# A change to a kernel

A Trainium2 kernel in raw Bass. Each change is traced through the code before it is run; then its result is given, and at the end why.

## The inputs

The reference program's inputs, by name, type and shape:

~~~text
L0_attn_query: float32 [16, 256, 128]
L0_attn_key: float32 [2, 256, 128]
L0_attn_value: float32 [2, 256, 128]
L0_attn_in_proj_weight: float32 [384, 128]
L0_attn_out_proj_weight: float32 [128, 128]
L0_ffn_router_w: float32 [8, 128]
L0_ffn_expert_fc: float32 [8, 128, 512]
L0_ffn_expert_proj: float32 [8, 128, 512]
L1_attn_key_in: float32 [8, 256, 128]
L1_attn_value: float32 [8, 256, 128]
L1_attn_qkv_w: float32 [384, 128]
L1_attn_qkv_b: float32 [384]
L1_attn_off_w: float32 [32, 128]
L1_attn_lin2_w: float32 [1, 32]
L1_attn_lin2_b: float32 [1]
L1_ffn_gate_w: float32 [8, 128]
L1_ffn_ln_w: float32 [128]
L1_ffn_ln_b: float32 [128]
L1_ffn_fc1s: float32 [8, 512, 128]
L1_ffn_b1s: float32 [8, 512]
L1_ffn_fc2s: float32 [8, 128, 512]
L1_ffn_b2s: float32 [8, 128]
~~~

## The kernel

This version passes the check below. Parts that the changes do not touch are left out, as marked.

~~~python
import concourse.bass as bass
from concourse import mybir
from collections import namedtuple
from contextlib import ExitStack
f32 = mybir.dt.float32
bf16 = mybir.dt.bfloat16
f16 = mybir.dt.float16
i32 = mybir.dt.int32
ALU = mybir.AluOpType
ACT = mybir.ActivationFunctionType
AX = mybir.AxisListType
D = 128
T = 256
NTOK = 4096
NB = NTOK // T
NT = NTOK // 128
H0 = 16
DH0 = D // H0
BIG = 1e30
MINUS_ONE_TWICE = -1.0058441162109375
EPS = 1e-5
class Seq:
    def __init__(self, j, k):
        self.n = 2 * j + k
        self.half = j + k // 2
        self.p = k % 2
class Quad:
    def __init__(self, j, k):
        self.n = 4 * j + k
        self.four = j + k // 4
        self.q, self.p = k % 4, k % 2
def later(s, n=2):
    return not (isinstance(s.n, int) and s.n < n)
class Steps:
    def __init__(self, eng, sem, seq, total):
        self.eng, self.sem, self.base, self.total, self.done = eng, sem, seq.n * total, total, 0
    def __call__(self, ins):
        self.done += 1
        assert self.done <= self.total
        ins.then_inc(self.sem, 1)
        self.eng.wait_ge(self.sem, self.base + self.done)
E8 = 8
NS = NTOK // 128 + E8 - 1
def hold(A, eng):
    eng.sem_inc(A["held"], 1)
NT_EARLY = 2 * (NTOK // T - 2)
def rank_tokens(nc, pe, ps, ones, below, hot, hot_sb, done):
    mm = nc.tensor.matmul
    for t in range(NT):
        if t == 0:
            pe.wait_ge(hot_sb, 1)
        if t == NT_EARLY:
            pe.wait_ge(hot_sb, 2)
        n = NT - t
        src = hot[:, t, :].unsqueeze(1).broadcast_to([128, n, E8])
        mm(ps[:, t + 1:NT + 1, :], ones[:], src, start=(t == 0), stop=True, skip_group_check=True)
    mm(ps[:, 0:NT, :], below[:], hot[:], start=False, stop=True, skip_group_check=True).then_inc(done, 1)
def attention0(nc, A, x, xT_in, x1d, qkd, wqkvT, woT, wo_cols, routerT, logits, slot, tile_expert, source, preload, NB=NB):
    ctx = ExitStack()
    with ctx:
        def sb(name, shape, dt=f32):
            return ctx.enter_context(nc.sbuf_tensor("a0_" + name, shape, dt))
        def sem(name):
            A["a0_sems"].append(ctx.enter_context(nc.semaphore("a0_" + name)))
            return A["a0_sems"][-1]
        ident, identb = A["ident"], A["identb"]
        HP = H0 // 2
        NQ = 5
# ... lines 69 to 81 left out
        qs, ks = [s[:, 0] for s in stack], [s[:, 1] for s in stack]
# ... lines 83 to 94 left out
        psR = ctx.enter_context(nc.psum_tensor("a0_psR", [128, 6, 512], f32))
        psO = ctx.enter_context(nc.psum_tensor("a0_psO", [128, 512], f32))
        psM = ctx.enter_context(nc.psum_tensor("a0_psM", [128, 512], f32))
        CHUNKS = ((0, 1), (1, 5), (5, 8), (8, 12), (12, NB))
        chunk_of = [c for c, (lo, hi) in enumerate(CHUNKS) for _ in range(lo, hi)]
        w_in, r_in, wq_scaled, centred = sem("w_in"), sem("r_in"), sem("wq_scaled"), sem("centred")
        consts, filled, ks_set, qs_set, va_set = (sem(n) for n in ("consts", "filled", "ks_set", "qs_set", "va_set"))
# ... lines 102 to 131 left out
        def batch(b):
            return b if 0 <= b < NB else None
        def stages(i):
            return [batch(i + ahead) for ahead in (4, 1, 0, -1, -2)]
        def project_slot(i):
            return 6 if i == -1 else 0
        def max_unit(i, s):
            b = batch(i + 1 if s < 3 else i + 2)
            return None if b is None else (b, s + 5 if s < 3 else s - 3)
        STEPS = range(-4, NB + 2)
        taken = []
        for i in STEPS:
            for s in range(HP):
                if max_unit(i, s):
                    taken.append((a_max, max_unit(i, s)))
                if batch(i) is not None:
                    taken.append((probs, (i, s)))
        place = {(sem_.num, unit): n for n, (sem_, unit) in enumerate(taken)}
        def banks(reader, unit):
            return 2 * (place[reader.num, unit] % 3)
        def wait_banks_free(pe, reader, unit):
            n = place[reader.num, unit]
            if n >= 3:
                by, (b, u) = taken[n - 3]
                pe.wait_ge(by, HP * b + u + 1)
        PLANES = ((0, 3), (1, 4), (2, 5), (0, 4), (1, 5), (0, 5))
        def load_stacks(eng, b, slots):
            planes = qkd[b % 2].rearrange("c r f t -> (c r) f t").rearrange("k (g h) t -> g k (h t)", h=HP)
            for n in slots:
                qp, kp = PLANES[n]
                eng.dma_start(stack[b % NQ][n:128:8].rearrange("g c h t -> g c (h t)"), planes[:, qp:kp + 1:kp - qp, :]
                              ).then_inc(stack_in[b % NQ], 16)
        def load_row(eng, b, part, a, x):
            r = 64 * x + 62 + a
            eng.dma_start(qs[b % NQ][r:r + 1], part[b % 2][:, x, :]).then_inc(rows_in[b % NQ], 16)
        @block.sync
        def _(sp):
# ... lines 169 to 176 left out
            for i in STEPS:
                P, V, B, F, G = stages(i)
                if P is not None:
                    if P >= 2:
                        sp.wait_ge(stack_in[(P - 2) % NQ], 16 * 6 * ((P - 2) // NQ + 1))
                    sp.wait_ge(qk_high, P + 1)
                    sp.wait_ge(qk_low, P + 1)
# ... lines 184 to 202 left out
                if P is not None:
                    sp.wait_ge(hml_out[P % 2], 16 * (P // 2 + 1))
                    if P >= NQ:
                        sp.wait_ge(s_ps, HP * (P - NQ + 1))
                    else:
                        sp.wait_ge(ks_set, 1)
                        sp.wait_ge(qs_set, 1)
                    load_stacks(sp, P, range(6) if P >= 1 else range(0, 6, 2))
            for p in range(2):
                sp.wait_ge(x1_out[p], 16 * (NB // 2))
        @block.gpsimd
        def _(pool):
            g = nc.gpsimd
            for m in (ident, identb):
                g.memset(m[:], 0.0)
            g.memset(maskA[:], 0.0)
# ... lines 219 to 222 left out
            g.affine_select(out=maskA[:], in_=maskA[:], pattern=[[0, 2], [-1, 128]], compare_op=ALU.is_ge,
                            fill=-BIG, base=0, channel_multiplier=1)
            g.affine_select(out=ident[:], in_=ident[:], pattern=[[-1, 128]], compare_op=ALU.not_equal, fill=1.0,
                            base=0, channel_multiplier=1).then_inc(consts, 1)
            for q in range(NQ):
                ins = g.memset(ks[q][:].rearrange("p u t -> p (u t)").bitcast(f32), MINUS_ONE_TWICE)
            ins.then_inc(ks_set, 1)
            def causal(b, u):
                pool.wait_ge(probs, HP * b + u + 1)
                diagonal = pr[u][:].rearrange("p x (k e) q -> p (x k) e q", e=2)[:, :, 0, :]
                g.affine_select(out=diagonal, in_=diagonal, pattern=[[0, 4], [1, 128]], compare_op=ALU.is_ge,
                                fill=0.0, base=0, channel_multiplier=-1).then_inc(masked, 1)
            for i in STEPS:
                P, V, B, F, G = stages(i)
# ... lines 237 to 263 left out
                if i == -2:
# ... lines 265 to 267 left out
                    g.memset(A["zero"][:], 0.0)
                    g.memset(A["ones"][:], 1.0)
                    g.memset(A["onesb"][:], 1.0).then_inc(A["consts"], 1)
                    pool.wait_ge(A["consts"], 1)
                if i == -2:
                    for out, pattern, base_ in ((eid, [[0, NT], [1, E8]], -E8), (tid, [[1, NS], [0, E8]], 0),
# ... lines 274 to 277 left out
        @block.tensor
        def _(pe):
            mm = nc.tensor.matmul
            pe.wait_ge(wq_scaled, 1)
            def half(x, n):
                return slice(64 * x, 64 * x + n)
            def router_weights():
                pe.wait_ge(centred, 1)
                pe.wait_ge(r_in, 48)
                mm(psO[:, 0:8], centre[:], wr[:], start=True, stop=True).then_inc(pre_ps, 1)
                pe.wait_ge(pre_sb, 1)
                mm(psO[:, 8:16], wc[:], wrc[:], start=True, stop=True).then_inc(pre_ps, 1)
            def max_mask(b, u):
                if u == 0:
                    pe.wait_ge(consts, 1)
                    pe.wait_ge(stack_in[b % NQ], 16 * 6 * (b // NQ + 1))
                wait_banks_free(pe, a_max, (b, u))
                r = banks(a_max, (b, u))
                for x in range(2):
                    mm(psR[:, r + x, 128:384], identb[:], maskA[:], start=True, stop=True)
            def max_scores(b, u):
                r, q, k = banks(a_max, (b, u)), qs[b % NQ], ks[b % NQ]
                for x in range(2):
                    mm(psR[:, r + x, T:384], q[half(x, 62), u, 0:128], k[half(x, 62), u, 0:128], start=False, stop=True,
                       skip_group_check=True, tile_position=(64 * x, 0))
                for x in range(2):
                    last = mm(psR[:, r + x, 0:T], q[half(x, 62), u, 128:T], k[half(x, 62), u, :], start=False, stop=True,
                              skip_group_check=True, tile_position=(64 * x, 0))
                last.then_inc(a_ps, 1)
            def exp_scores(b, u):
                if u == 0:
                    pe.wait_ge(rows_in[b % NQ], 64 * (b // NQ + 1))
                wait_banks_free(pe, probs, (b, u))
                r, q, k = banks(probs, (b, u)), qs[b % NQ], ks[b % NQ]
                for x in range(2):
                    mm(psR[:, r + x, 0:T], k[half(x, 64), u, 0:128], q[half(x, 64), u, :], start=True, stop=True,
                       tile_position=(64 * x, 0))
                for x in range(2):
                    last = mm(psR[:, r + x, T:384], k[half(x, 64), u, 128:T], q[half(x, 64), u, 128:T], start=True, stop=True,
                              tile_position=(64 * x, 0))
                last.then_inc(s_ps, 1)
            def weigh_values(b, g, x):
                for c in range(4):
                    u = 4 * g + c
                    mm(psO[32 * c:32 * c + 32, 0:T], va[b % 3][:, u, 16 * x:16 * x + 32],
                       pr[u][:, x, 0:2, :].rearrange("p k q -> p (k q)"), start=(x == 0), stop=True,
                       skip_group_check=True, tile_position=(0, 32 * c))
                for c in range(4):
                    u = 4 * g + c
                    last = mm(psO[32 * c:32 * c + 32, 128:T], va[b % 3][:, HP + u, 16 * x:16 * x + 32], pr[u][:, x, 2, :],
                              start=False, stop=True, skip_group_check=True, tile_position=(0, 32 * c))
                if x == 1:
                    last.then_inc(pv_done, 1)
            def tr(out, in_):
                return nc.tensor.transpose(out, in_, ident[:])
            def o_transpose(b, g):
                pe.wait_ge(o_sb, 2 * b + g + 1)
                for t in range(2):
                    last = tr(psO[:, 128 * t:128 * t + 128], oT[:, 128 * t:128 * t + 128])
                last.then_inc(otr_ps, 1)
            def out_project(b, t):
                tokens = slice(128 * t, 128 * t + 128)
                o = psM[:, 256 * t:256 * t + D + 8]
                mm(o[:, D:D + 8], xT[:, T * b + 128 * t:T * b + 128 * t + 128], wrc[:], start=True, stop=True)
                return mm(o, onT[:, tokens], won[:], start=False, stop=True, skip_group_check=True)
            for i in STEPS:
                P, V, B, F, G = stages(i)
                for s in range(HP):
# ... lines 346 to 375 left out
                    if s == 3 and V is not None:
                        if P is not None:
                            pe.wait_ge(qk_rest, P + 1 if project_slot(i) == 0 else P)
                        else:
                            pe.wait_ge(y_sb, G + 1)
                            pe.wait_ge(lg_sb, G + 1)
# ... lines 382 to 392 left out
                    if s == 4 and F is not None:
                        pe.wait_ge(on_sb, 2 * F + 2)
                        for t in range(2):
                            last = tr(psO[:, 128 * t:128 * t + 128], on[:, t].rearrange("p g n d -> p (g n d)"))
                        last.then_inc(onT_ps, 1)
                    if s in (5, 6) and B is not None:
# ... lines 399 to 421 left out
            def stream(n):
                for _ in range(n):
                    mm(psR[:, 5, 0:128], ident[:], A["ones"][:], start=True, stop=True)
            rank_tokens(nc, pe, rank, A["onesb"], A["below"], hot, hot_sb, ranked)
            stream(12)
            pe.wait_ge(inner_sb, 1)
            for t in range(NT):
                if t % 8 == 0:
                    pe.wait_ge(inner_sb, t // 8 + 2)
                last = mm(psO[:, 0:NS], in_tile[:, :, t], numbered[:, :, t], start=(t == 0), stop=(t == NT - 1))
            last.then_inc(listed, 1)
        @block.scalar
        def _(act):
# ... lines 435 to 437 left out
            def router_weights():
                act.wait_ge(pre_ps, 1)
                a.copy(wrc[:], psO[:, 0:8]).then_inc(pre_sb, 1)
                act.wait_ge(pre_ps, 2)
                a.copy(won[:, D:D + 8], psO[:, 8:16]).then_inc(pre_sb, 1)
            def values(b, g):
                act.wait_ge(pv_done, 2 * b + g + 1)
                if 2 * b + g >= 1:
                    act.wait_ge(otr_ps, 2 * b + g)
                a.copy(oT[:], psO[:, 0:T]).then_inc(o_sb, 1)
            for i in STEPS:
                P, V, B, F, G = stages(i)
                for s in range(HP):
# ... lines 451 to 462 left out
                    if s == 4 and V is not None:
                        act.wait_ge(v_ps, V + 1)
                        if V >= 3:
                            act.wait_ge(pv_done, 2 * (V - 3) + 2)
                        else:
                            act.wait_ge(va_set, 2)
                        a.copy(va[V % 3][:].rearrange("p n (x r) -> p n x r", x=2)[:, :, :, 0:DH0].rearrange("p n x r -> p x n r"),
                               psM[:, 0:T].rearrange("p (x n d) -> p x n d", x=2, d=DH0)).then_inc(v_sb, 1)
                    if s == 5 and V is not None:
                        act.wait_ge(mT_ps, V + 1)
                        if V >= 2:
                            act.wait_ge(rows_in[(V - 2) % NQ], 64 * ((V - 2) // NQ + 1))
                        a.copy(mhi[V % 2][:].rearrange("r x q -> r (x q)"), psM[0:2 * HP, 0:T]).then_inc(mhi_sb, 1)
                        if V == 0:
# ... lines 477 to 482 left out
                    if s == 5 and F is not None:
                        act.wait_ge(onT_ps, F + 1)
                        if F >= 1:
                            act.wait_ge(y_ps, F)
                        a.copy(onT[:], psO[:, 0:T]).then_inc(onT_sb, 1)
                    if s == 7 and B is not None:
                        values(B, 0)
                    if B is not None:
# ... lines 491 to 494 left out
                        a.activation(pr[s][:, :, 0:3, :].rearrange("p x k q -> p x (k q)"), psR[:, r:r + 2, 0:384], ACT.Exp
                                     ).then_inc(probs, 1)
                    if s == 5 and G is not None:
                        act.wait_ge(nr_sb, G + 1)
# ... lines 499 to 507 left out
        def _(dve):
            v = nc.vector
            def normalise(b, g):
                dve.wait_ge(otr_ps, 2 * b + g + 1)
                o = psO[:, 0:T].rearrange("p (t n r) -> p t n r", t=2, r=16)
                v.reciprocal(rc[:], o[:, :, :, DH0]).then_inc(rc_sb, 1)
                dve.wait_ge(rc_sb, 2 * b + g + 1)
                if g == 0 and b >= 1:
                    dve.wait_ge(onT_ps, b)
                v.tensor_tensor(on[:, :, g], o[:, :, :, 0:DH0], rc[:].unsqueeze(3).broadcast_to([128, 2, 8, DH0]), ALU.mult
                                ).then_inc(on_sb, 1)
            def residual(b):
                dve.wait_ge(y_ps, b + 1)
                dve.wait_ge(x_in[4 * b // NB], 16)
                if b >= 1:
                    dve.wait_ge(x1_sb, b)
                o = psM[:].rearrange("p (t c) -> p t c", t=2)
                v.tensor_tensor(y[:], o[:, :, 0:D], xall[:, 2 * b:2 * b + 2, :], ALU.add).then_inc(y_sb, 1)
                v.tensor_copy(logits[:, 2 * b:2 * b + 2, :], o[:, :, D:D + 8]).then_inc(lg_sb, 1)
# ... lines 527 to 540 left out
            def link(ins):
                n[0] += 1
                ins.then_inc(step, 1)
                dve.wait_ge(step, n[0])
# ... lines 545 to 560 left out
            for i in STEPS:
                P, V, B, F, G = stages(i)
                if i == -4:
                    for q in range(NQ):
                        ins = v.memset(qs[q][:].rearrange("p u t -> p (u t)").bitcast(f32), 0.0)
                    ins.then_inc(qs_set, 1)
                    dve.wait_ge(consts, 1)
                    v.tensor_scalar(centre[:], ident[:], 1.0 / D, None, ALU.subtract).then_inc(centred, 1)
                for s in range(HP):
                    if s == 0 and G is not None:
# ... lines 571 to 588 left out
                    if s == 5 and V is not None:
                        dve.wait_ge(mhi_sb, V + 1)
                        if V >= 2:
                            dve.wait_ge(rows_in[(V - 2) % NQ], 64 * ((V - 2) // NQ + 1))
                        v.tensor_tensor(mlo[V % 2][:].rearrange("r x q -> r (x q)"), psM[0:2 * HP, 0:T],
                                        mhi[V % 2][:].rearrange("r x q -> r (x q)"), ALU.subtract).then_inc(mlo_sb, 1)
# ... lines 595 to 613 left out
            link(v.tensor_copy(tiles[:], cnt[:]))
            dve.wait_ge(A["consts"], 1)
            link(v.tensor_tensor_scan(ends[:], A["ones"][:, 0:E8], tiles[:], 0.0, ALU.mult, ALU.add))
            link(v.tensor_tensor(base[:, 0, :], ends[:], tiles[:], ALU.subtract))
# ... lines 618 to 638 left out
BITS, WAYS = 30, 3
ROUNDS = BITS // 2
SEG = 128 // E8
NM, NN, HALFTOK = 16, 32, NTOK // 2
CHUNK = 8
class ChoiceConstants:
    PARTS = 10
    def __init__(self, nc, sb, sem):
        self.nc = nc
        self.group, self.lead = sb("c_group", [128, 128], bf16), sb("c_lead", [128, E8])
        self.bits = sb("c_bits", [128, ROUNDS, WAYS], i32)
        self.first = sb("c_first", [128, 2 * E8 * NT])
        self.group8, self.place = sb("c_group8", [128, 128]), sb("c_place", [128, 8, 128], f16)
        self.iotam, self.iotan = sb("c_iotam", [128, NM, E8], f16), sb("c_iotan", [128, NN, E8], f16)
        self.token = sb("c_token", [128, NT // CHUNK, CHUNK // 2, NM * E8], f16)
        self.tokenf = sb("c_tokenf", [128, NT])
        self.filled, self.made = sem("c_filled"), sem("c_made")
# ... lines 656 to 701 left out
    def make_bits(self, pool):
        for c in range(ROUNDS):
            for j in range(WAYS):
                self.nc.gpsimd.memset(self.bits[:, c, j:j + 1], (j + 1) << (BITS - 2 - 2 * c))
def experts0(nc, A, x1d, ys, fc, pj, tile_expert, source, early, attend):
    ctx = ExitStack()
    with ctx:
        def sb(name, shape, dt=f32):
            return ctx.enter_context(nc.sbuf_tensor("e0_" + name, shape, dt))
        def sem(name):
            return ctx.enter_context(nc.semaphore("e0_" + name))
# ... lines 713 to 719 left out
        ROUNDS = (NS + 3) // 4
        TAIL = NS - 4 * (ROUNDS - 1)
# ... lines 722 to 730 left out
            def store(s):
                sp.wait_ge(y_sb, s.n + 1)
                sp.dma_start(yv[s.n], yt[s.q][:]).then_inc(y_out[s.q], 16)
# ... lines 734 to 743 left out
        def _(pool):
            for n in range(NS):
                if n >= 4:
                    pool.wait_ge(xT_ps, n - 3)
                pool.indirect_dma_start(xt[n % 4][:], None, x1d, bass.IndirectOffsetOnAxis(ap=source[:, n:n + 1], axis=0)
                                        ).then_inc(x_in[n % 4], 16)
            for s in A["a0_sems"]:
                pool.sem_clear(s)
            att.gpsimd(pool)
        @block.tensor
        def _(pe):
            mm = nc.tensor.matmul
            def transpose(s):
                pe.wait_ge(x_in[s.q], 16 * (s.four + 1))
                if later(s):
                    pe.wait_ge(xT_sb, s.n - 1)
                nc.tensor.transpose(psX[s.p][:, 0:128], xt[s.q][:], A["ident"][:]).then_inc(xT_ps, 1)
            def up(s):
                pe.wait_ge(xT_sb, s.n + 1)
                pe.wait_ge(w1_sb, s.n + 1)
                if later(s):
                    pe.wait_ge(relu_sb, s.n - 1)
                for c in range(4):
                    last = mm(psH[s.p][:, 128 * c:128 * c + 128], w1[s.q][:, 128 * c:128 * c + 128], xT[s.p][:],
                              start=True, stop=True)
                last.then_inc(h_ps, 1)
            pe.wait_ge(early, 32 * E8)
            def down(s):
                e = pe.value_load(tile_expert[0:1, bass.ds(s.n, 1)], min_val=0, max_val=E8 - 1)
                pe.wait_ge(h_sb, s.n + 1)
                if later(s):
                    pe.wait_ge(y_sb, s.n - 1)
                for c in range(4):
                    last = mm(psY[s.p][:, 0:D], hT[s.p][:, c, :], pj[:, bass.ds(e, 1), c, :].rearrange("p o d -> p (o d)"),
                              start=(c == 0), stop=(c == 3))
                last.then_inc(y_ps, 1)
# ... lines 780 to 782 left out
            def round(j):
                for k in range(4):
                    transpose(Quad(j, k + 2))
                    up(Quad(j, k + 1))
                    down(Quad(j, k))
# ... lines 788 to 799 left out
            def copy_x(s):
                act.wait_ge(xT_ps, s.n + 1)
                if later(s):
                    act.wait_ge(h_ps, s.n - 1)
                nc.scalar.copy(xT[s.p][:], psX[s.p][:, 0:128]).then_inc(xT_sb, 1)
            def relu(s):
                act.wait_ge(h_ps, s.n + 1)
                if later(s):
                    act.wait_ge(h_sb, s.n - 1)
                nc.scalar.activation(hr[s.p][:], psH[s.p][:], ACT.Relu).then_inc(relu_sb, 1)
            def out(s):
                act.wait_ge(y_ps, s.n + 1)
                if later(s, 4):
                    act.wait_ge(y_out[s.q], 16 * s.four)
                nc.scalar.copy(yt[s.q][:], psY[s.p][:, 0:D]).then_inc(y_sb, 1)
# ... lines 815 to 817 left out
            def round(j):
                for k in range(4):
                    copy_x(Quad(j, k + 2))
                    relu(Quad(j, k + 1))
                    out(Quad(j, k))
# ... lines 823 to 834 left out
            def weights(s):
                e = dve.value_load(tile_expert[0:1, bass.ds(s.n, 1)], min_val=0, max_val=E8 - 1)
                if later(s, 4):
                    dve.wait_ge(h_ps, s.n - 3)
                nc.vector.tensor_copy(w1[s.q][:], fc[:, bass.ds(e, 1), :].rearrange("p o f -> p (o f)")).then_inc(w1_sb, 1)
            def square(s):
                dve.wait_ge(relu_sb, s.n + 1)
                if later(s):
                    dve.wait_ge(y_ps, s.n - 1)
                r = hr[s.p][:]
                nc.vector.tensor_tensor(hT[s.p][:].rearrange("p c t -> p (c t)"), r, r, ALU.mult).then_inc(h_sb, 1)
# ... lines 846 to 848 left out
            def round(j):
                for k in range(4):
                    weights(Quad(j, k + 2))
                    square(Quad(j, k))
# ... lines 853 to 863 left out
WINDOWS = [4, 16, 64, 32]
FAR = 1e9
W1 = T + 128
def attention1(nc, A, x1d, ys, slot, wqkvT, qkvb_col, qkvb_row, off, lin2T, lin2b, gateT, x3d, acc, logits,
               choice, choose,
               ctx, y_out, y_out_times, y_sb, NB=NB):
    def sb(name, shape, dt=f32):
        return ctx.enter_context(nc.sbuf_tensor("a1_" + name, shape, dt))
    def sem(name):
        return ctx.enter_context(nc.semaphore("a1_" + name))
    ident = A["ident"]
    DG = D + E8
    wqk = sb("wqk", [D, 2 * D])
    wvg = sb("wvg", [D, DG])
    PH = DH1 + E8
# ... lines 879 to 916 left out
    x3 = [sb(f"x3{p}", [128, 2, D]) for p in range(2)]
    psS = A["banks"][:, 0:H1]
    psO, psM, psP, psZ = (A["banks"][:, H1 + n] for n in range(4))
    ZC = 400
    SUMS = 192
    w_in, filled, consts, consts_dve, bias_sb, idg_zero = (
        sem(n) for n in "w_in filled consts consts_dve bias_sb idg_zero".split())
    pre_ps, pre_sb = sem("pre_ps"), sem("pre_sb")
    x1_in = [sem(f"x1_in{p}") for p in range(2)]
    y_in = [sem(f"y_in{p}") for p in range(2)]
    x3_out = [sem(f"x3_out{p}") for p in range(2)]
    (z_sb, n_step, var2, r2_step, rstd2, x2_sb, x2b_sb, x2T_ps, r2T_sb, qk_ps, qk_sb, v_ps, v_sb, th_sb, dx_step, mask_sb,
     a_ps, a_max, nm_sb, nmT_ps, nmT_sb, s_ps, probs, pv_done, on_sb, rc_sb, og_sb, gsum_sb, otr_ps, y3_sb, gl_sb, n3_step, var3, r3_step,
     rstd3, lg_step, lg_sb, x3_sb) = (
        sem(n) for n in "z_sb n_step var2 r2_step rstd2 x2_sb x2b_sb x2T_ps r2T_sb qk_ps qk_sb v_ps v_sb th_sb dx_step mask_sb "
        "a_ps a_max nm_sb nmT_ps nmT_sb s_ps probs pv_done on_sb rc_sb og_sb gsum_sb otr_ps y3_sb gl_sb n3_step var3 r3_step "
        "rstd3 lg_step lg_sb x3_sb".split())
    half = T // 2
    def stages(i):
        return [b if 0 <= b < NB else None for b in (i + 5, i + 4, i + 3, i + 2, i + 2, i + 1, i, i - 1, i - 2)]
    STEPS = range(-5, NB + 2)
    chosen = choose(ctx, lg_sb)
    x1v = x1d.rearrange("(b t p) d -> b p t d", t=2, p=128)
    def weights(sp, n):
        for dst, src in ((wqk[:], wqkvT[:, 0:2 * D]), (wvg[:, 0:D], wqkvT[:, 2 * D:]), (bcol[:], qkvb_col), (wof[:], off),
                         (wl[:], lin2T), (wg[:], gateT), (vb[:, 0, :], qkvb_row.broadcast_to([128, D])),
                         (nb[:], lin2b.broadcast_to([128, 1])))[2 * n:2 * n + 2]:
            sp.dma_start(dst, src).then_inc(w_in, 16)
        if n >= 2:
            sp.dma_start(x1t[n - 2][:], x1v[n - 2]).then_inc(x1_in[n - 2], 16)
    def sync(sp):
        accv = acc.rearrange("(b t p) d -> b p t d", t=2, p=128)
        x3v = x3d.rearrange("(b t p) d -> b p t d", t=2, p=128)
        for i in STEPS:
            L, N, P, V, K, M, E, F, X = stages(i)
# ... lines 952 to 964 left out
    def gpsimd(pool):
        g = nc.gpsimd
        def load(b):
            if b >= 2:
                pool.wait_ge(z_sb, b - 1)
            for t in range(2):
                pool.indirect_dma_start(yg[b % 2][:, t, :], None, ys, bass.IndirectOffsetOnAxis(
                    ap=slot[:, 2 * b + t:2 * b + t + 1], axis=0)).then_inc(y_in[b % 2], 16)
# ... lines 973 to 982 left out
        g.affine_select(out=dif[:, T:W1], in_=dif[:, T:W1], pattern=[[1, 128]], compare_op=ALU.is_ge, fill=FAR,
                        base=0, channel_multiplier=-1).then_inc(consts, 1)
        choice.make_bits(pool)
        for q in range(4):
# ... lines 987 to 989 left out
        def scale_and_shift(ve, mv, rs, nr, step, b, done):
            g.tensor_tensor(rs, ve, A["mhalf"][:, 0:2], ALU.pow).then_inc(step, 1)
            pool.wait_ge(step, b + 1)
            for t in range(2):
                ins = g.tensor_scalar(nr[:, t, :], mv[:, t, 0:1], -1.0, rs[:, t, :], ALU.mult, ALU.mult)
            ins.then_inc(done, 1)
        def norm_rows(b):
            pool.wait_ge(var2, b + 1)
            if b >= 1:
                pool.wait_ge(x2_sb, b)
            scale_and_shift(ve[:], mv[:], rs[:], nr[:], r2_step, b, rstd2)
        for i in STEPS:
            L, N, P, V, K, M, E, F, X = stages(i)
# ... lines 1003 to 1009 left out
                pool.wait_ge(x1_in[N % 2], 16 * (N // 2 + 1))
                pool.wait_ge(y_in[N % 2], 32 * (N // 2 + 1))
                pool.wait_ge(x2_sb, N - 1)
                g.tensor_tensor(z[N % 2][:], x1t[N % 2][:], yg[N % 2][:], ALU.add).then_inc(z_sb, 1)
            if N is not None and i < 0:
                norm_rows(N)
            if L is not None and L >= 2:
                load(L)
            if P is not None and i >= 0:
                if i == 0:
                    pool.wait_ge(w_in, 16 * 8)
                pool.wait_ge(x2_sb, P + 1)
                if P >= 5:
                    pool.wait_ge(y3_sb, P - 4)
                g.tensor_tensor(x2b[P % 5][:], x2[P % 2][:], vb[:].broadcast_to([128, 2, D]), ALU.add).then_inc(x2b_sb, 1)
            if X is not None:
                if X == 0:
                    pool.wait_ge(pre_sb, 3)
                pool.wait_ge(gl_sb, X + 1)
                g.tensor_tensor(gl[X % 2][:], gl[X % 2][:], vbg[:].broadcast_to([128, 2, E8]), ALU.add).then_inc(lg_step, 1)
                pool.wait_ge(lg_step, X + 1)
                g.tensor_tensor(logits[:, 2 * X:2 * X + 2, :], gl[X % 2][:], roots[:, 2 * X:2 * X + 2, :].broadcast_to([128, 2, E8]), ALU.mult
                                ).then_inc(lg_sb, 1)
            if N is not None and i >= 0:
                norm_rows(N)
            if 0 <= i - 2 < choice.PARTS:
                choice.make(pool, i - 2)
        chosen.gpsimd(pool)
    def tensor(pe):
        mm = nc.tensor.matmul
        def unread(n):
            for _ in range(n):
                mm(psO[:, 0:128], ident[:], A["ones"][:], start=True, stop=True)
        pe.wait_ge(w_in, 16 * 8)
        mm(psZ[:, 0:1], wof[:], wl[:], start=True, stop=True, tile_position=(0, 0)).then_inc(pre_ps, 1)
        pe.wait_ge(consts_dve, 1)
        mm(psZ[:, 8:16], centre[:], wg[:], start=True, stop=True).then_inc(pre_ps, 1)
        pe.wait_ge(pre_sb, 2)
        mm(psZ[:, 16:24], bcol[:, 2:3].broadcast_to([128, 128]), wgc[:], start=True, stop=True).then_inc(pre_ps, 1)
        pe.wait_ge(y_sb, NS)
        unread(36)
        pe.wait_ge(pre_sb, 3)
        def rows(h):
            return slice(32 * h, 32 * h + 32)
        def scores_for_max(b):
            pe.wait_ge(mask_sb, b + 1)
            pe.wait_ge(qk_sb, b + 1)
            q, k = qT[b % 4], kT[b % 4]
            for h in range(H1):
                if h % 2 == 0 and b >= 2:
                    pe.wait_ge(probs, 2 * (b - 2) + h // 2 + 1)
                mm(psS[:, h, 0:W1], far[:], mk[b % 3][:, h, :], start=True, stop=True)
            for h in range(H1):
                mm(psS[:, h, T:W1], q[rows(h), 128:T], k[rows(h), 128:T], start=False, stop=True,
                   skip_group_check=True, tile_position=(32 * h, 0))
            for h in range(H1):
                last = mm(psS[:, h, 0:T], q[rows(h), 0:128], k[rows(h), :], start=False, stop=True,
                          skip_group_check=True, tile_position=(32 * h, 0))
            last.then_inc(a_ps, 1)
        def scores(b):
            q, k, m = qT[b % 4], kT[b % 4], nmT[b % 2]
            for h in range(H1):
                if h % 2 == 0:
                    if b + 1 < NB:
                        pe.wait_ge(a_max, 2 * (b + 1) + h // 2 + 1)
                    else:
                        pe.wait_ge(probs, 2 * (b - 1) + h // 2 + 1)
                for c in range(3):
                    cols = slice(128 * c, 128 * c + 128)
                    mm(psS[:, h, cols], mk[b % 3][:, h, cols], far[:], start=(c == 0), stop=True, skip_group_check=True)
            pe.wait_ge(nmT_sb, b + 1)
# ... lines 1081 to 1093 left out
        def weigh_values(b):
            pe.wait_ge(v_sb, b + 1)
            pe.wait_ge(probs, 2 * b + 2)
            if b >= 1:
                pe.wait_ge(on_sb, b)
            p = pr[b % 2]
            for h in range(H1):
                mm(psO[rows(h), 0:T], va[b % 5][:, 1, rows(h)], p[:, h, 128:W1], start=True, stop=True,
                   tile_position=(0, 32 * h))
            for h in range(H1):
                mm(psO[rows(h), 0:128], va[b % 5][:, 0, rows(h)], p[:, h, 0:128], start=False, stop=True,
                   skip_group_check=True, tile_position=(0, 32 * h))
            for h in range(H1):
                mm(psO[rows(h), T:2 * T], A["ones"][:, 0:32], p[:, h, 128:W1], start=False, stop=True,
                   skip_group_check=True, tile_position=(0, 32 * h))
            for h in range(H1):
                last = mm(psO[rows(h), T:T + 128], A["ones"][:, 0:32], p[:, h, 0:128], start=False, stop=True,
                          skip_group_check=True, tile_position=(0, 32 * h))
            last.then_inc(pv_done, 1)
        for i in STEPS:
            L, N, P, V, K, M, E, F, X = stages(i)
            if M is not None:
                scores_for_max(M)
            if V is not None:
                pe.wait_ge(qk_sb, V + 1)
                for t in range(2):
                    mm(psP[:, DG * t:DG * t + DG], x2T[:, 128 * t:128 * t + 128], wvg[:], start=True, stop=True)
                for t in range(2):
                    last = mm(psP[:, ZC + t:ZC + t + 1], r2T[:, 128 * t:128 * t + 128], weff[:], start=True, stop=True)
                last.then_inc(v_ps, 1)
                if V <= 1:
                    unread(3)
            if F is not None:
                weigh_values(F)
            if P is not None:
                pe.wait_ge(x2_sb, P + 1)
                if P >= 1:
                    pe.wait_ge(th_sb, P)
                for t in range(2):
                    last = nc.tensor.transpose(psP[:, 128 * t:128 * t + 128], x2[P % 2][:, t, :], ident[:])
                last.then_inc(x2T_ps, 1)
                if P <= 2:
                    unread(3)
            if E is not None:
                scores(E)
            if P is not None:
                pe.wait_ge(r2T_sb, P + 1)
                for c in range(2):
                    last = mm(psP[:, T * c:T * c + T], wqk[:, D * c:D * c + D], x2T[:], start=True, stop=True)
                last.then_inc(qk_ps, 1)
                if P == 0:
                    unread(3)
            if F is not None:
                pe.wait_ge(on_sb, F + 1)
                if F >= 1:
                    pe.wait_ge(og_sb, F)
                for t in range(2):
                    mm(psM[:, T * t + SUMS:T * t + SUMS + H1], oT[:, T + 128 * t:T + 128 * t + 128], pick[:], start=True, stop=True)
                for t in range(2):
                    last = mm(psM[:, T * t:T * t + H1 * PH], oT[:, 128 * t:128 * t + 128], idg[:].rearrange("p h c -> p (h c)"),
                              start=True, stop=True)
                last.then_inc(otr_ps, 1)
            if M is not None:
                pe.wait_ge(nm_sb, M + 1)
                if M >= 1:
                    pe.wait_ge(nmT_sb, M)
                nc.tensor.transpose(psZ[:, 0:128], nm[M % 2][:].rearrange("p h s -> p (h s)"), ident[:]).then_inc(nmT_ps, 1)
        chosen.tensor(pe)
    def scalar(act):
# ... lines 1163 to 1176 left out
        for i in STEPS:
            L, N, P, V, K, M, E, F, X = stages(i)
            if V is not None:
# ... lines 1180 to 1183 left out
                if V >= 2:
                    act.wait_ge(dx_step, V - 1)
                out = psP[:, 0:2 * DG].rearrange("p (t c) -> p t c", t=2)
                a.copy(va[V % 5][:], out[:, :, 0:D]).then_inc(v_sb, 1)
                a.copy(xg[V % 5][:], out[:, :, D:DG])
                a.activation(th[V % 2][:, :, 0], psP[:, ZC:ZC + 2], ACT.Tanh, bias=nbh[:], scale=0.5).then_inc(th_sb, 1)
            if P is not None:
                act.wait_ge(x2T_ps, P + 1)
                a.copy(x2T[:], psP[:, 0:T])
                a.activation(r2T[:], psP[:, 0:T], ACT.Relu).then_inc(r2T_sb, 1)
            if F is not None:
                act.wait_ge(pv_done, F + 1)
                if F >= 1:
                    act.wait_ge(otr_ps, F)
                a.copy(oT[:], psO[:]).then_inc(on_sb, 1)
            if E is not None:
                act.wait_ge(s_ps, E + 1)
                if E >= 2:
                    act.wait_ge(pv_done, E - 1)
                for j in range(2):
                    a.activation(pr[E % 2][:, 2 * j:2 * j + 2, :], psS[:, 2 * j:2 * j + 2, 0:W1], ACT.Exp).then_inc(probs, 1)
            if X is not None:
                act.wait_ge(rstd3, X + 1)
# ... lines 1207 to 1212 left out
            if P is not None:
                act.wait_ge(qk_ps, P + 1)
                if P >= 4:
                    act.wait_ge(s_ps, P - 3)
                a.activation(qT[P % 4][:], psP[:, 0:T], ACT.Identity, bias=bq8[:], scale=2.0 * T ** -0.5)
                a.activation(kT[P % 4][:], psP[:, T:2 * T], ACT.Identity, bias=bcol[:, 1:2]).then_inc(qk_sb, 1)
            if M is not None:
                act.wait_ge(nmT_ps, M + 1)
# ... lines 1221 to 1233 left out
    def vector(dve):
        v = nc.vector
        v.tensor_scalar(centre[:], ident[:], 1.0 / D, None, ALU.subtract)
        v.tensor_scalar(far[:], ident[:], -BIG, None, ALU.mult)
        v.memset(idg[:], 0.0).then_inc(idg_zero, 1)
        v.tensor_copy(pick[:], ident[:, 0:128:32])
        dve.wait_ge(idg_zero, 1)
        v.tensor_copy(idg[:, :, 0:DH1], ident[:].rearrange("p (h c) -> p h c", h=H1))
        v.tensor_reduce(lead[0][:], ident[:, 0:128:32], AX.X, ALU.add)
        v.tensor_reduce(lead[1][:], ident[:, 2:128:32], AX.X, ALU.add).then_inc(consts_dve, 1)
        dve.wait_ge(consts_dve, 1)
        for t in range(2):
            ins = v.tensor_scalar(minus[t][:], A["onesb"][:], lead[t][:], -1.0, ALU.mult, ALU.mult)
        ins.then_inc(consts_dve, 1)
        def norm(b, src, st, mv, ve, step, var):
            for t in range(2):
                ins = v.bn_stats(st[:, t, :], src[:, t, :])
            ins.then_inc(step, 1)
            dve.wait_ge(step, 2 * b + 1)
            for t in range(2):
                ins = v.bn_aggr(mv[:, t, :], st[:, t, :])
            ins.then_inc(step, 1)
            dve.wait_ge(step, 2 * b + 2)
            v.tensor_scalar(ve, mv[:, :, 1:2], EPS, None, ALU.add).then_inc(var, 1)
        dve.wait_ge(consts, 1)
        for i in STEPS:
            L, N, P, V, K, M, E, F, X = stages(i)
# ... lines 1261 to 1325 left out
CAP = NTOK // E8
F1 = 4 * D
def choose1(nc, A, logits, scored, ids, w1, w2, fc1T, fc2T, w_in, choice, ctx, scores_sb):
    f16 = mybir.dt.float16
    NC = NT // CHUNK
    def sb(name, shape, dt=f32):
        return ctx.enter_context(nc.sbuf_tensor("c1_" + name, shape, dt))
    def sem(name):
        return ctx.enter_context(nc.semaphore("c1_" + name))
# ... lines 1335 to 1366 left out
    def weights(sp, e):
        sp.dma_start(w1[:, e], fc1T[e]).then_inc(w_in, 16)
        sp.dma_start(w2[:, e], fc2T[e]).then_inc(w_in, 16)
    def sync(sp):
        sp.wait_ge(rows_sb, 1)
        sp.dma_start(scored.rearrange("(t p) e -> p t e", p=128), rows[:]).then_inc(pb_out, 16)
        sp.wait_ge(pb_out, 16)
    def gpsimd(pool):
        g = nc.gpsimd
        g.tensor_tensor(var[:], A["roots"][:], A["roots"][:], ALU.mult).then_inc(var_sb, 1)
        pool.wait_ge(var_sb, 1)
        g.tensor_tensor(var[:], var[:], A["moments"][:, :, 1:2], ALU.mult).then_inc(var_sb, 1)
        pool.wait_ge(var_sb, 2)
        g.tensor_scalar(var[:], var[:], EPS, None, ALU.add).then_inc(var_sb, 1)
        pool.wait_ge(var_sb, 3)
        g.tensor_tensor(rows[:, :, E8:], var[:], A["mhalf"][:, 0:1, :].broadcast_to([128, NT, 1]), ALU.pow)
        pool.wait_ge(p_sb, 1)
        g.tensor_scalar(rows[:, :, 0:E8], pb[:], 0.5, None, ALU.mult).then_inc(rows_sb, 1)
    def scalar(act):
        act.wait_ge(step, 2)
        nc.scalar.activation(pb[:], pb[:], ACT.Exp).then_inc(p_exp, 1)
        act.wait_ge(choice.made, 1)
        for c in range(NC):
            act.wait_ge(hotm_sb, c + 1)
            for t in range(CHUNK * c, CHUNK * c + CHUNK // 2):
                ins = nc.scalar.activation(weighted[:, t], hotm[:, t].rearrange("p m e -> p (m e)"), ACT.Identity,
                                           scale=choice.tokenf[:, t:t + 1])
            ins.then_inc(weighted_act, 1)
    def tensor(pe):
        mm = nc.tensor.matmul
        pe.wait_ge(x_sb, 1)
        for u in range(2):
            last = nc.tensor.transpose(psT[:, 128 * u:128 * u + 128],
                                       byx[:, u].rearrange("p e s -> p (e s)"), A["ident"][:])
        last.then_inc(t_ps, 1)
        pe.wait_ge(choice.made, 1)
        for r in range(ROUNDS):
            pe.wait_ge(c_sb, r + 1)
            mm(psC[:, 0:WAYS], group[:], cnt[:], start=True, stop=True).then_inc(c_ps, 1)
        pe.wait_ge(thr_sb, 1)
        mm(psC[:, 8:16], best[ROUNDS % 2][:, 0:1].broadcast_to([128, 128]), lead[:], start=True, stop=True).then_inc(row_ps, 1)
        pe.wait_ge(mask_sb, 1)
        h = hot[:].rearrange("p m e t -> p (m e t)")
        mm(psE[:], A["onesb"][:], h, start=True, stop=True).then_inc(ranked, 1)
        mm(psG[:], notbelow[:], h, start=True, stop=True).then_inc(ranked, 1)
        for t in range(NT):
            if t % CHUNK == 0:
                pe.wait_ge(weighted_dve, t // CHUNK + 1)
                pe.wait_ge(weighted_act, t // CHUNK + 1)
            last = mm(psI[:, 0:NN * E8], weighted[:, t, :], hotn[:, t].rearrange("p n e -> p (n e)"),
                      start=(t == 0), stop=(t == NT - 1))
        last.then_inc(list_ps, 1)
        pe.wait_ge(list_sb, 1)
        for n in range(8):
            last = mm(psZ[:, 0:32], place[:, n], lists[:, 4 * n:4 * n + 4, :].rearrange("p n e -> p (n e)"),
                      start=(n == 0), stop=(n == 7))
        last.then_inc(ids_ps, 1)
    def vector(dve):
        v = nc.vector
        n = [0]
        def link(ins):
            n[0] += 1
            ins.then_inc(step, 1)
            dve.wait_ge(step, n[0])
# ... lines 1431 to 1440 left out
        v.tensor_tensor(notbelow[:], A["below"][:], A["onesb"][:], ALU.subtract)
        v.tensor_reduce(own[:, 0, :], A["ident"][:].rearrange("p (m e) -> p e m", e=E8), AX.X, ALU.add).then_inc(own_sb, 1)
        dve.wait_ge(choice.made, 1)
        v.tensor_copy(cand[:], bits[:, 0, :]).then_inc(cand_sb, 1)
# ... lines 1445 to 1509 left out
def experts1(nc, A, tab, acc, out, ids, w1, w2, w_in, b1c, b2c, lnw, lnb):
    ctx = ExitStack()
    R = D + E8 + 1
    C = CAP // 128
    AHEAD = 3
    RING = AHEAD + 1
    with ctx:
        def sb(name, shape, dt=f32):
            return ctx.enter_context(nc.sbuf_tensor("e1_" + name, shape, dt))
        def sem(name):
            return ctx.enter_context(nc.semaphore("e1_" + name))
        def psum(name):
            return ctx.enter_context(nc.psum_tensor("e1_" + name, [128, 512], f32))
# ... lines 1523 to 1532 left out
        G = 4
        NG = NT // G
# ... lines 1535 to 1549 left out
        def _(sp):
            for dst, src in ((lw[:], lnw), (lb[:], lnb), (b1[:], b1c.rearrange("e p c -> p e c")), (b2[:], b2c)):
                sp.dma_start(dst, src).then_inc(c_in, 16)
            sp.wait_ge(added, 16 * C * E8)
            for g in range(NG):
                sp.dma_start(fx[g][:], av[g]).then_inc(fx_in[g], 16)
            for g in range(NG):
                sp.wait_ge(fo_sb, g + 1)
                sp.dma_start(ov[g], fo[g][:]).then_inc(stored, 16)
            sp.wait_ge(stored, 16 * NG)
        @block.gpsimd
        def _(pool):
            def gather(e):
                if e >= RING:
                    pool.wait_ge(o_sb, e - RING + 1)
                for a in range(C):
                    pool.indirect_dma_start(xg[e % RING][:, a, :], None, tab, bass.IndirectOffsetOnAxis(
                        ap=ids[:, C * e + a:C * e + a + 1], axis=0)).then_inc(x_in[e % RING], 16)
            def scatter(e):
                pool.wait_ge(o_sb, e + 1)
                if e >= 1:
                    pool.wait_ge(added, 16 * C * e)
                for a in range(C):
                    pool.indirect_dma_start(acc, bass.IndirectOffsetOnAxis(ap=ids[:, C * e + a:C * e + a + 1], axis=0),
                                            ot[e % 2][:, a, :], None, compute_op=ALU.add).then_inc(added, 16)
# ... lines 1575 to 1586 left out
            def normed(e):
                dve.wait_ge(x_in[e % RING], 16 * C * (e // RING + 1))
                if e >= 2:
                    dve.wait_ge(x_ps, e - 1)
                x = xg[e % RING]
                v.tensor_tensor(yn[e % 2][:], x[:, :, 0:D], x[:, :, R - 1:R].broadcast_to([128, C, D]), ALU.mult
                                ).then_inc(yn_sb, 1)
            def weighted(e):
                dve.wait_ge(z_ps, e + 1)
                if e >= 2:
                    dve.wait_ge(added, 16 * C * (e - 1))
                v.tensor_tensor(ot[e % 2][:], psZ[e % 2][:].rearrange("p (a d) -> p a d", d=D),
                                xg[e % RING][:, :, D + e:D + e + 1].broadcast_to([128, C, D]), ALU.mult).then_inc(o_sb, 1)
# ... lines 1600 to 1604 left out
            def moments(g):
                dve.wait_ge(fx_in[g], 16)
                for t in range(G):
                    ins = v.bn_stats(st[:, g, t, :], fx[g][:, t, :])
                ins.then_inc(st_sb, 1)
                dve.wait_ge(st_sb, g + 1)
                for t in range(G):
                    ins = v.bn_aggr(mv[:, g, t, :], st[:, g, t, :])
                ins.then_inc(mv_sb, 1)
                dve.wait_ge(mv_sb, g + 1)
                v.tensor_scalar(ve[:, g, :], mv[:, g, :, 1], EPS / 4, None, ALU.add).then_inc(ve_sb, 1)
            def shift(g):
                dve.wait_ge(rs_sb, g + 1)
                v.scalar_tensor_tensor(nr[:, g, :], mv[:, g, :, 0], -1.0, rs[:, g, :], ALU.mult, ALU.mult).then_inc(nr_sb, 1)
# ... lines 1619 to 1628 left out
            def transposed(e):
                act.wait_ge(x_ps, e + 1)
                if e >= 2:
                    act.wait_ge(h_ps, 4 * (e - 1))
                a_.activation(yT[e % 2][:], psX[:], ACT.Identity, bias=lb[:], scale=lw[:]).then_inc(yT_sb, 1)
# ... lines 1634 to 1655 left out
            def transpose_in(e):
                pe.wait_ge(yn_sb, e + 1)
                if e >= 1:
                    pe.wait_ge(yT_sb, e)
                for a in range(C):
                    last = nc.tensor.transpose(psX[:, 128 * a:128 * a + 128], yn[e % 2][:, a, :], A["ident"][:])
                last.then_inc(x_ps, 1)
            def up(e):
                pe.wait_ge(yT_sb, e + 1)
                for c in range(4):
                    if e >= 1:
                        pe.wait_ge(h_sb, 4 * (e - 1) + c + 1)
                    mm(psH[c][:], w1[:, e, 128 * c:128 * c + 128], yT[e % 2][:], start=True, stop=True).then_inc(h_ps, 1)
            def down(e):
                if e >= 1:
                    pe.wait_ge(dT_sb, e)
                for c in range(4):
                    pe.wait_ge(h_sb, 4 * e + c + 1)
                    last = mm(psD[:], w2[:, e, c, :], hT[e % 2][:, c, :], start=(c == 0), stop=(c == 3))
                last.then_inc(d_ps, 1)
            def transpose_out(e):
                pe.wait_ge(dT_sb, e + 1)
                if e >= 2:
                    pe.wait_ge(o_sb, e - 1)
                for a in range(C):
                    last = nc.tensor.transpose(psZ[e % 2][:, 128 * a:128 * a + 128], dT[e % 2][:, 128 * a:128 * a + 128],
                                               A["ident"][:])
                last.then_inc(z_ps, 1)
# ... lines 1684 to 1695 left out
def build(nc, x, xT, qkv0, wo0, wo0c, router, fc, pj, qkv1, b1col, b1row, off, lin2, lin2b, gate, lnw, lnb, fc1, b1s, fc2, b2s, out):
    ctx = ExitStack()
    with ctx:
        def sb(name, shape, dt=f32):
            return ctx.enter_context(nc.sbuf_tensor(name, shape, dt))
        def sem(name):
            return ctx.enter_context(nc.semaphore(name))
        def dram(name, shape, dt=f32):
            return nc.dram_tensor(name, shape, dt).ap()
        A = {"ident": sb("ident", [128, 128]), "identb": sb("identb", [128, 128], bf16),
# ... lines 1706 to 1718 left out
        early, late, consts = sem("early"), sem("late"), sem("consts")
        def preload(sp, e):
            sp.dma_start(fcs[:, e], fc[:, e]).then_inc(early, 16)
            sp.dma_start(pjs[:, e], pj[:, e]).then_inc(early, 16)
        A["consts"] = consts
        attention0(nc, A, x, xT, x1d, qkd, qkv0, wo0, wo0c, router, logits, slot, tile_expert, source, preload)
        def choose(*stage):
            return choose1(nc, A, logits, tab[:, D:], ids, fcs, pjs, fc1, fc2, late, choice, *stage)
        def attend(*stage):
            return attention1(nc, A, x1d, ys, slot, qkv1, b1col, b1row, off, lin2, lin2b, gate, tab[:, 0:D], acc, logits, choice, choose,
                              *stage)
        with nc.psum_tensor("banks", [128, 8, 512], f32) as A["banks"]:
# ... lines 1731 to 1733 left out
def kernel(**inputs):
# ... lines 1735 to 1737 left out
    def a(name):
        return np.asarray(inputs[name])
    w0 = a("L0_attn_in_proj_weight").T
    def by_dim(w):
        return w.reshape(D, 2, H0 // 2, DH0).transpose(0, 1, 3, 2).reshape(D, D)
    def by_pair(w):
        return w.reshape(2, 2, 4, DH0, D).transpose(1, 2, 0, 3, 4).reshape(D, D)
# ... lines 1745 to 1769 left out
    args = [nc.dram_tensor(n, v.shape, mybir.dt.from_np(v.dtype), kind="ExternalInput").ap() for n, v in arrays.items()]
    out = nc.dram_tensor("out_x", (NTOK, D), f32, kind="ExternalOutput").ap()
# ... lines 1772 to 1775 left out
~~~

## The check

Each version is built for the chip and then run in the instruction-level simulator with its race detector on. The run must end, and the outputs must be finite and agree with the reference within bounds. A version can fail by a data race, a semaphore race, a deadlock, NaN or inf, wrong values, a read of memory that it has not written, or a refusal by the build. The simulator fills memory that was never written with NaN and refuses most reads of bytes that still belong to an earlier tile.

## Change 1, to the kernel above

~~~diff
--- before.py
+++ after.py
@@ -305,10 +305,15 @@
                               skip_group_check=True, tile_position=(64 * x, 0))
                 last.then_inc(a_ps, 1)
             def exp_scores(b, u):
+                wait_banks_free(pe, probs, (b, u))
+                r, q, k = banks(probs, (b, u)), qs[b % NQ], ks[b % NQ]
+                if u == 0 and b == 0:
+                    pe.wait_ge(A["consts"], 1)
+                if u == 0 and b <= 1:
+                    for _ in range(6):
+                        mm(psR[:, r, 0:128], ident[:], A["ones"][:], start=True, stop=True)
                 if u == 0:
                     pe.wait_ge(rows_in[b % NQ], 64 * (b // NQ + 1))
-                wait_banks_free(pe, probs, (b, u))
-                r, q, k = banks(probs, (b, u)), qs[b % NQ], ks[b % NQ]
                 for x in range(2):
                     mm(psR[:, r + x, 0:T], k[half(x, 64), u, 0:128], q[half(x, 64), u, :], start=True, stop=True,
                        tile_position=(64 * x, 0))
@@ -1044,10 +1049,11 @@
         mm(psZ[:, 0:1], wof[:], wl[:], start=True, stop=True, tile_position=(0, 0)).then_inc(pre_ps, 1)
         pe.wait_ge(consts_dve, 1)
         mm(psZ[:, 8:16], centre[:], wg[:], start=True, stop=True).then_inc(pre_ps, 1)
+        unread(6)
         pe.wait_ge(pre_sb, 2)
         mm(psZ[:, 16:24], bcol[:, 2:3].broadcast_to([128, 128]), wgc[:], start=True, stop=True).then_inc(pre_ps, 1)
         pe.wait_ge(y_sb, NS)
-        unread(36)
+        unread(32)
         pe.wait_ge(pre_sb, 3)
         def rows(h):
             return slice(32 * h, 32 * h + 32)
@@ -1121,8 +1127,8 @@
                 for t in range(2):
                     last = mm(psP[:, ZC + t:ZC + t + 1], r2T[:, 128 * t:128 * t + 128], weff[:], start=True, stop=True)
                 last.then_inc(v_ps, 1)
-                if V <= 1:
-                    unread(3)
+                if V <= 2:
+                    unread(3 if V <= 1 else 8)
             if F is not None:
                 weigh_values(F)
             if P is not None:
~~~

### Trace

1. The hunks.
 - `exp_scores`: `wait_banks_free` and the `r, q, k` line move ahead of the `rows_in` wait. A wait on `A["consts"]` is added for (0,0). Six matmuls into `psR[:, r, 0:128]` are added for b = 0 and 1 at u = 0, reading `ident` and `A["ones"]`.
 - `attention1.tensor` prologue: `unread(6)` is added between the second and third psZ matmuls, and `unread(36)` becomes 32 after the `y_sb` wait.
 - V stage: `unread(8)` is added at V = 2, into psO.

2. `exp_scores` operands. `A["ones"]` is written by `g.memset(A["ones"][:], 1.0)`. The next Pool memset carries `.then_inc(A["consts"], 1)`, and completion means all eight cores are done; each core takes its share in order. PE waits for 1. `ident` is covered by `pe.wait_ge(consts, 1)` in `max_mask(0, 0)`, at i = -2, s = 3. `stream` already uses the same operand pair into 128 columns, so shapes and dtypes are legal.

3. Can the new wait hang? Pool makes the increment at i = -2. Printed Pool work that needs exp results is `causal`, which waits on `probs` of a batch B; B is None at i = -2. PE first needs the increment at i = 0. Lines 237 to 267 are partly left out, but no printed line forms a cycle.

4. Is bank r free? `taken` puts a_max (0,0..4) at places 0..4, (0,5..7) at 5..7, (1,0..4) at 8..12 and (1,5) at 13, so probs (0,0) is at 14, with r = 4. Place 11 is a_max (1,3), and the wait is for 12. For b = 1, probs (1,0) is at place 30, with r = 0. Place 27 is a_max (2,4), and the wait is for 21. Both waits now precede the added matmuls, so the old reader of the bank is done.

5. Do the extra values survive? The real matmul into `psR[:, r, 0:T]` has `start=True`. By the Trainium skill this clears the bank's bits and overwrites, and matmuls complete in program order. Columns T:384 come from x = 0's second matmul, also with `start=True`. Nothing stale reaches Exp. For u > 0 only the order of two waits changes, and no PE work stands between them.

6. Hunk 3. V = i + 2, so V = 2 falls at i = 0, where F = -1 is None. The first `weigh_values` is at i = 1, with `start=True` on its first matmul in each column tile. The first ACT read of psO follows `pv_done`. So `unread(8)` overwrites nothing live.

7. Hunk 2: what is psO here? `psO, psM, psP, psZ = (A["banks"][:, H1 + n] ...)`, and `psS = A["banks"][:, 0:H1]`. `A["banks"]` is `[128, 8, 512]` f32, 16 KiB per partition, the whole of PSUM. The four psS heads and four single banks fill eight, so H1 = 4 and psO is bank 4. The experts' psX, psH and psY, two each, must therefore live inside these eight banks. Their definition is left out.

8. Which expert readers are still open when PE reaches `unread(6)`? NS = 32 + 7 = 39, so the last tile is n = 38, p = 0.
 - psX's reader, `copy_x(38)`, is ordered by `xT_sb` before `up(38)`.
 - psH's reader, `relu(38)`, is ordered through `relu_sb`, `square` and `h_sb` before `down(38)`.
 - psY[0]'s reader, `out(38)`, waits for `y_ps` = 39 and signals `y_sb` = 39. On PE `pe.wait_ge(y_sb, NS)` covers it, and that wait stands after `unread(6)`.

9. Do the waits before `unread(6)` stand in? `w_in` counts DMAs. `consts_dve` comes from DVE ops that build centre, far, idg, pick and lead; the printed ones wait only on `idg_zero`. Neither follows ACT's `out(38)`. `down(38)` itself waits for `y_sb` = 37, so `out(36)`, the previous psY[0] read, is closed, while `out(38)` and psY[1]'s `out(37)` are open.

10. So if psY[0] or psY[1] is bank 4, the matmuls of `unread(6)` write it while ACT may still read it. The skill says TensorE writing against a ScalarE read of one bank and quadrant collides. Six expert banks in the order X, H, Y from bank 0 put psY in banks 4 and 5. That fits psZ, bank 7, alone being written before the `y_sb` wait in the passing code, and psO only after it. Were psY elsewhere, the step would be clean.

11. Weighing. Hunks 1 and 3 close. The remaining weight is on `unread(6)`, which writes psO ahead of the wait for the experts' last PSUM read. The bank map is unseen, so this is likely rather than certain. The forecast is a PSUM race between `unread(6)` and `out(38)` on the expert output bank.

Verdict before the run: it fails with a data race (chance of passing: 38 in 100).

### Result

The version failed with a data race.

~~~text
PsumBankConflict: PSUM bank conflict (core 0): Activation READ(banks) and the earlier PE WRITE(banks) both use PSUM bank 4, partitions 0-31, and nothing orders them: the earlier instruction is PE instruction #2498 and engine Activation is only synchronized with PE instructions through #2490.
Prior Instruction I-6723 :  PE Matmult out=[dt.float32@banks_set+2048:[[4096, 128], [1, 128]]] in=[dt.float32@ones_set:[[128, 128], [1, 128]], dt.float32@ident_set:[[128, 128], [1, 128]]] start_tensor_calc=True stop_tensor_calc=True tile_size=(128, 128) tile_position=(0, 0) 
Current Instruction I-8373 : ACT TensorCopy wait:S[e0_y_out2]>=144 out=[dt.float32@e0_yt2_set:[[128, 128], [1, 128]]] in=[dt.float32@banks_set+2048:[[4096, 128], [1, 128]]]  update:S[e0_y_sb]++1
  F
~~~

## Trying a fix

Steps 8 to 10 found it: PE #2498 is in `unread(6)`, writing bank 4, `psO`; I-8373, waiting for `e0_y_out2` 144, is `out(38)`, while PE order reaches only #2490. The repair needs a bank without open readers; `psP`, bank 6, is likely unused by the experts.

~~~diff
--- before.py
+++ after.py
@@ -1043,12 +1043,12 @@
     def tensor(pe):
         mm = nc.tensor.matmul
-        def unread(n):
+        def unread(n, bank=psO):
             for _ in range(n):
-                mm(psO[:, 0:128], ident[:], A["ones"][:], start=True, stop=True)
+                mm(bank[:, 0:128], ident[:], A["ones"][:], start=True, stop=True)
         pe.wait_ge(w_in, 16 * 8)
         mm(psZ[:, 0:1], wof[:], wl[:], start=True, stop=True, tile_position=(0, 0)).then_inc(pre_ps, 1)
         pe.wait_ge(consts_dve, 1)
         mm(psZ[:, 8:16], centre[:], wg[:], start=True, stop=True).then_inc(pre_ps, 1)
-        unread(6)
+        unread(6, psP)
         pe.wait_ge(pre_sb, 2)
         mm(psZ[:, 16:24], bcol[:, 2:3].broadcast_to([128, 128]), wgc[:], start=True, stop=True).then_inc(pre_ps, 1)
~~~

The six matmuls keep their place but leave bank 4 to `out(38)`. The first printed reads of `psP` wait for `x2T_ps`, after PE has overwritten the columns read. The later `unread` calls still use `psO` behind the `y_sb` wait. No count or space changes. The remaining risk is the unseen expert bank map: a reader in bank 6 would conflict again, though six expert banks from 0 fit the message. A pass is likely. Chance of passing: 88 in 100.

The patched version passed the check.

The run confirms that the six matmuls in `psP` close the reported conflict; the patched version was not run on a chip. The patch cures the fault, adds no wait and keeps the filler where the change put it. "PE order reaches only #2490" is loose: that number is how far Activation is synchronised with PE. That the experts leave bank 6 alone was a guess at left-out lines. No run tested hunks 1 and 3 alone.

## Why change 1 failed

The Trainium skill gives the rule: a TensorE write and a ScalarE read of one PSUM bank and quadrant must be ordered, whatever the addresses. Before the change every `unread` of `attention1` stood behind `pe.wait_ge(y_sb, NS)`, and that wait covers the experts' last output copy.

A chip could be harmed too (not run): the skill gives a collision error and wrong data, and a matmul landing first overwrites the columns `out(38)` copies.

The trace in hindsight. Steps 8 to 10 decided it: `out(38)` still open, covered on PE only by waits that stand after `unread(6)`, such as the `y_sb` wait. One sentence of step 5 is false: for u > 0 no order of waits changes, because the `rows_in` wait stands under `if u == 0`; the two waits swap only at u = 0, and for b ≥ 2 no PE work stands between them. That does not touch the verdict. The places and waits in step 4 recount correctly (14 and 30; 12 and 21), as do n = 38, p = 0 and the wait for 37 in steps 8 and 9. Step 10 guessed the bank map from left-out lines; the message settles that `psY[0]` is bank 4, while `psY[1]` in bank 5 remains likely. Step 3 rests partly on left-out Pool lines and on the unprinted calls of `exp_scores`. The patched version keeps hunks 1 and 3 of the change, which supports the rest of steps 2 to 6 in the simulator.

To carry over. When filler matmuls are added ahead of a wait, find which PSUM bank their output shares with the preceding stage, and check that a wait already passed on PE covers that stage's last read of the bank.
